# A change to a kernel

A Trainium2 kernel in raw Bass. Each change is traced through the code before it is run; then its result is given, and at the end why.

## The inputs

The reference program's inputs, by name, type and shape:

~~~text
x: float32 [1, 256, 1024]
ctx_4096: float32 [1, 4096, 1024]
L0_xattn_Wq: float32 [1536, 1024]
L0_xattn_Wk: float32 [384, 1024]
L0_xattn_Wv: float32 [384, 1024]
L0_xattn_Wo: float32 [1024, 1536]
L0_attn_w_q: float32 [1024, 1024]
L0_attn_w_k: float32 [1024, 1024]
L0_attn_w_v: float32 [1024, 1024]
L0_attn_w_out: float32 [1024, 1024]
L0_ffn_route_w: float32 [8, 1024]
L0_ffn_A: float32 [8, 16, 1024]
L0_ffn_Bw: float32 [8, 1024, 16]
L1_xattn_Wq: float32 [1024, 1024]
L1_xattn_Wk: float32 [1024, 256]
L1_xattn_Wv: float32 [1024, 256]
L1_xattn_Wo: float32 [1024, 1024]
L1_attn_Wq: float32 [1024, 1024]
L1_attn_Wk: float32 [1024, 256]
L1_attn_Wv: float32 [1024, 256]
L1_attn_Wo: float32 [1024, 1024]
L1_attn_cos: float32 [1024, 32]
L1_attn_sin: float32 [1024, 32]
L1_ffn_rmsnorm_weight: float32 [1024]
L1_ffn_Wg: float32 [2752, 1024]
L1_ffn_Wu: float32 [2752, 1024]
L1_ffn_Wd: float32 [1024, 2752]
~~~

## The kernel

This version passes the check below. Parts that the changes do not touch are left out, as marked.

~~~python
from collections import namedtuple
from contextlib import ExitStack
import numpy as np
import concourse.bass as bass
from concourse import mybir
F32 = mybir.dt.float32
F32R = mybir.dt.float32r
BF16 = mybir.dt.bfloat16
ALU = mybir.AluOpType
ACT = mybir.ActivationFunctionType
AX_X = mybir.AxisListType.X
P = 128
BANK = 512
ROUND = 12582912.0
QMAX = 127.0
T, D, CTX = 256, 1024, 4096
TT, KT = T // P, D // P
FF = 2752
# ... lines 19 to 21 left out
G0 = H0 // KV0
ROWS0 = H0 * HD0 // P
KV1, HD1, G1 = 8, 32, 4
S0 = CTX + T
NS0 = S0 // P
VW = P
V1W = KV1 * HD1
E_, R = 8, 16
SHARED = """x_in const_in scales_set ident_b_set small variance deviation xn_set
    panel_in0 panel_in1 panel_in2 panel_read unit_high unit_split unit_read row_made x_added x_stats""".split()
LATENT = """stage_in0 stage_in1 stage_in2 stage_in3 stage_in4 stage_in5 stage_in6 turned x_high_set x_split xnT_set wq_high_set wq_split q_made fourth_set q_high_set q_split
    w_high_set w_split c_high_set c_split made k_high_set v_high_set bank_read
    k_sent0 k_sent1 k_sent2 v0_sent0 v0_sent1 v1_sent0 v1_sent1 ones_set tops_turned top_high_set tops_split
    tops_placed q_low_sent q_low_in xnT_sent""".split()
WHOLE = """wf_in0 wf_in1 wf_in2 topped inverted inverse_sent0 inverse_sent1 inverse_in wt_in0 wt_in1 wt_in2 wt_in3 scaled shifted
    rounded spilled0 spilled1 spilled2 spilled3""".split()
CROSS = """kv_in0 kv_in1 kv_in2 kv_in3 key_ones scored exped low_set weighed raw_set acc_read normed out_high out_split""".split()
CAUSAL = """tables_in ones_set turned xnT_high_set xnT_split mask_set rot_read rot_done v_taken
    q_turned placed_act placed_dve k_turned kT_act kT_dve scored topped exped probs_turned moved_act moved_dve
    weighed o_set o_high_set o_split""".split()
SECOND = """k_in0 k_in1 rep_in0 rep_in1 rep_in2 rep_in3 q_in0 q_in1 v_in0 v_in1 ones_set turned xnT_set q_made
    q_high_set q_low_set max_made max_read neg_set neg_turned t_high_set tops_in scored exped added weighed summed
    q_panel_in upper_set products_read sums_read inverted normed shifted o_high_set o_split""".split()
# ... lines 45 to 51 stand in the diff
    def up(self, step=1):
        self.total += step
        return self.semaphore, step
    def at(self, n):
        return self.semaphore, self.base + n
    def now(self):
        return self.semaphore, self.total
def flags(kind, names, semaphores):
    return namedtuple(kind, names)(*[Flag(z) for z in semaphores[:len(names)]])
def follow(kind, names, earlier):
    own = flags(kind, names, [f.semaphore for f in earlier])
    for mine, before in zip(own, earlier):
        mine.total = mine.base = before.total
    return own
def panel_plan(a):
    plan = []
    def halved(name, rows, k, split):
        for half in range(2):
            for first in range(0, rows, 4):
                plan.append((a[name][half, :, first * BANK:(first + 4) * BANK], 4 * BANK, k, split))
    halved("wo0", ROWS0, P, True)
    for name in ("wq_a", "wk_a", "wv_a", "wo_a"):
        halved(name, KT, P, True)
# ... lines 75 to 85 left out
def build(nc, a, out):
# ... lines 87 to 102 left out
    with ExitStack() as ctx:
        def sb(stack, name, shape, dtype=F32, side="left"):
            return stack.enter_context(nc.sbuf_tensor(name, shape, dtype, side=side))
        def new(stage, names):
            return [ctx.enter_context(nc.semaphore(f"{stage}_{n}")) for n in names]
        psum = ctx.enter_context(nc.psum_tensor("psum", [P, 8, BANK], F32))
# ... lines 109 to 113 left out
        lora = flags("Lora", LORA, new("lora", LORA))
        ffn = flags("Ffn", FFN, new("ffn", FFN))
        x = sb(ctx, "x", [P, TT, D])
        ident = sb(ctx, "ident", [P, P])
        stats = sb(ctx, "stats", [P, TT, 2, 6])
# ... lines 119 to 124 left out
        def begin():
# ... lines 126 to 128 left out
            sp.dma_start(ident[:], a["ident"]).then_inc(*s.const_in.up(16))
            act.wait_ge(*s.const_in.at(16))
            act.activation(ident_b[:], ident[:], ACT.Copy).then_inc(*s.ident_b_set.up())
        def dve_moments():
            dve.wait_ge(*s.small.now())
            for t in range(TT):
                done = dve.bn_aggr(moments[:, t, :], stats[:, t].rearrange("p h s -> p (h s)"))
            done.then_inc(*s.small.up())
        def dve_variance(eps, factor=1.0):
            dve.wait_ge(*s.small.now())
            dve.tensor_scalar(tiny[:, 0, :], moments[:, :, 1], factor, eps, ALU.mult,
                              ALU.add).then_inc(*s.variance.up())
        def act_deviation(n):
            act.wait_ge(*s.variance.at(n))
            act.activation(tiny[:, 1, :], tiny[:, 0, :], ACT.Sqrt).then_inc(*s.deviation.up())
        def dve_inverse_root(n):
            v, sd, r, w = (tiny[:, i, :] for i in range(4))
            dve.wait_ge(*s.deviation.at(n))
            dve.reciprocal(r, sd).then_inc(*s.small.up())
            dve.wait_ge(*s.small.now())
            dve.tensor_tensor(w, v, r, ALU.mult).then_inc(*s.small.up())
            dve.wait_ge(*s.small.now())
            dve.tensor_tensor(w, w, r, ALU.mult).then_inc(*s.small.up())
            dve.wait_ge(*s.small.now())
            dve.tensor_scalar(w, w, -0.5, 1.5, ALU.mult, ALU.add).then_inc(*s.small.up())
            dve.wait_ge(*s.small.now())
# ... lines 155 to 165 stand in the diff
            for j in range(2):
                for t in range(TT):
                    k, at = 2 * i + j, (j * TT + t) * P
                    done = pe.transpose(psum[:, bank, at:at + P], src(t, slice(k * P, k * P + P)), ident[:])
            done.then_inc(*flag.up())
        def pe_turn_normed(n, src, first_bank, flag):
            for t in range(TT):
                pe.wait_ge(*s.xn_set.at(TT * (n - 1) + t + 1))
                for i in range(KT // 2):
                    for j in range(2):
                        k, at = 2 * i + j, (j * TT + t) * P
                        done = pe.transpose(psum[:, first_bank + i, at:at + P], src(t, slice(k * P, k * P + P)), ident[:])
                    if t == TT - 1:
                        done.then_inc(*flag.up())
        def bank_pair(bank):
            return psum[:, bank, :].rearrange("p (j n) -> p j n", j=2)
        plan = panel_plan(a)
        panels_in = (s.panel_in0, s.panel_in1, s.panel_in2)
        panel_stack, panel = ExitStack(), []
        unit_tiles = {}
        def unit_panel(u):
            return u // 2 if u < WO1 else PANEL_WO1 + (u - WO1) // 2
        def panel_unit(p):
# ... lines 189 to 202 left out
        def sp_panel(p):
            source, width, k, _ = plan[p]
            if p == WQ1 + 3:
                sp.dma_start(q_panel[0:k, 0:width], source).then_inc(*second.q_panel_in.up(16))
                return
            if p >= 3:
                if plan[p - 3][3]:
                    sp.wait_ge(*s.unit_split.at(panel_unit(p - 3) + 2))
                elif p - 3 < WQ1:
                    sp.wait_ge(*s.panel_read.at(p - 3 - ROUTE + 1))
                else:
                    sp.wait_ge(*second.q_made.at(4 if p - 3 < WQ1 + 2 else 8))
            sp.dma_start(panel[p % 3][0:k, 0:width], source).then_inc(*panels_in[p % 3].up(16))
# ... lines 216 to 219 left out
        def act_split(u):
# ... lines 221 to 224 left out
            act.activation(unit_pair(u)[0], unit_source(u), ACT.Copy).then_inc(*s.unit_high.up())
# ... lines 226 to 229 left out
        def pe_unit(u, k, stationary, banks, last, by_rows=False):
            high_w, low_w = unit_pair(u)
            pe.wait_ge(*s.unit_split.at(u + 1))
            for r, t in [(r, t) for t in range(TT) for r in range(2)] if by_rows else [(r, t) for r in range(2) for t in range(TT)]:
                at = slice(r * BANK, (r + 1) * BANK)
                high, low, ready = stationary[k + r]
                if ready and t == 0:
                    pe.wait_ge(*ready)
# ... lines 238 to 264 left out
        def dve_add_to_x(n, t, bank):
            block = x[:, t, n * BANK:(n + 1) * BANK]
            dve.tensor_tensor(block, psum[:, bank, :], block, ALU.add).then_inc(*s.x_added.up())
            dve.wait_ge(*s.x_added.now())
            dve.bn_stats(stats[:, t, n, :], block).then_inc(*s.small.up())
        def act_output(u0, per, ahead, upto):
            for u in range(2 * per):
                if u == per - 1:
                    act.activation(tiny[:, 7, 0:1], ident[:, 0:1], ACT.Sqrt)
                if u0 + u + ahead < upto:
                    act_split(u0 + u + ahead)
        def dve_output(nth, u0, per, ahead, upto, banks):
            for u in range(2 * per):
                if u % per == per - 1:
                    for t in range(TT):
# ... lines 280 to 283 left out
                        dve_add_to_x(u // per, t, banks[TT * (u // per) + t])
                if u0 + u + ahead < upto and u < 2 * per - 1:
                    dve_split(u0 + u + ahead)
        def dve_invert_row(rows, result, turned, few, read_flag, done_flag=s.small):
            n = rows.shape[-1]
            dve.transpose(turned, rows).then_inc(*read_flag.up())
            dve.wait_ge(*read_flag.now())
            dve.reciprocal(few, turned.rearrange("p (b j) -> p b j", j=32)[:, :, 0]).then_inc(*s.small.up())
# ... lines 292 to 296 left out
        class Whole:
            def __init__(self, q, blocks, rows, turned, inverses):
                self.q, self.blocks, self.rows, self.turned, self.inverses = q, blocks, rows, turned, inverses
# ... lines 300 to 314 left out
            def tile(self, r):
                n = r % len(self.turned)
                return self.turned[n], self.wt_in[n], self.spilled[n], r // len(self.turned)
            def turned_place(self, grid, z, i, m):
                return grid[:, 2 * m:2 * m + 2, i * BANK:i * BANK + self.width_of(z, i)]
            def dve_find_top(self, m):
# ... lines 321 to 323 left out
                n, slot = z * FT + tile, m % len(self.rows)
                top = w_parts[:, tile // 4, tile % 4, part:part + 1] if z == 2 else w_top[0:height, n:n + 1]
                dve.wait_ge(*self.wf_in[slot].at(16 * (m // len(self.rows) + 1)))
                dve.tensor_reduce(top, self.rows[slot][0:height, 0:cols], AX_X, ALU.max,
# ... lines 328 to 339 left out
            def pool_multiply(self, r):
                block, z, i, m = self.pairs[r]
                width = self.width_of(z, i)
                tile, wt_in, _, times = self.tile(r)
                both = tile[:, 0:2 * width].rearrange("p (z n) -> p z n", z=2)
# ... lines 345 to 347 left out
                pool.tensor_tensor(both, both,
                                   self.inverses[block % 2][:, 0:width].unsqueeze(1).broadcast_to([P, 2, width]),
                                   ALU.mult).then_inc(*self.q.scaled.up())
            def act_shift(self, r):
# ... lines 352 to 354 left out
                act.activation(tile[:, 0:2 * z], tile[:, 0:2 * z], ACT.Copy, bias=ROUND).then_inc(*self.q.shifted.up())
            def act_round(self, r):
# ... lines 357 to 359 left out
                act.activation(tile.bitcast(BF16)[:, 0:2 * z], tile[:, 0:2 * z], ACT.Copy,
# ... lines 361 to 367 left out
            def sp_load_rows(self, m):
# ... lines 369 to 371 left out
                slot, count = m % len(self.rows), len(self.rows)
                if m >= count:
                    sp.wait_ge(*self.q.topped.at(m - count + 1))
                sp.dma_start(self.rows[slot][0:height, 0:cols],
                             a[f"ffn_w{z}"][tile * P:tile * P + height, first:first + cols]).then_inc(
                                 *self.wf_in[slot].up(16))
            def sp_load_turned(self, r):
                _, z, i, m = self.pairs[r]
                tile, wt_in, spilled, times = self.tile(r)
                width = self.width_of(z, i)
                if times:
                    sp.wait_ge(*spilled.at(16 * times))
                sp.dma_start(tile[:, 0:2 * width].rearrange("p (z n) -> p z n", z=2),
                             self.turned_place(a[f"ffn_t{z}"].rearrange("(k p) n -> p k n", p=P), z, i, m)).then_inc(
                                 *wt_in.up(16))
            def sp_spill(self, r):
                _, z, i, m = self.pairs[r]
                tile, _, spilled, _ = self.tile(r)
                width = self.width_of(z, i)
                destination = (self.turned_place(qd_dram, z, i, m) if z == 2
                               else q_dram[z, i, :, 2 * m:2 * m + 2, 0:width])
                sp.wait_ge(*self.q.rounded.at(r + 1))
                sp.dma_start(destination, tile.bitcast(BF16)[:, 0:2 * width].rearrange(
# ... lines 395 to 400 left out
            def sp_load_inverses(self, block):
                n0, _ = self.row_columns(*self.blocks[block])
                width = self.width_of(*self.blocks[block])
# ... lines 404 to 406 left out
                sp.dma_start(self.inverses[block % 2][:, 0:width],
                             inverse_dram.rearrange("n p -> (n p)")[n0 * P:n0 * P + width].partition_broadcast(P)
# ... lines 409 to 418 left out
        def latent_stage():
# ... lines 420 to 422 left out
            rows = [sb(phase, f"wf_rows{i}", [P, D]) for i in range(3)]
            turned = [sb(phase, "wf_turned", [P, 2 * BANK])]
            xnT = sb(phase, "xnT_ab", [P, KT, T])
# ... lines 426 to 428 left out
            with ExitStack() as early:
# ... lines 430 to 433 left out
                with ExitStack() as first:
                    xn = sb(first, "xn_ab", [P, TT, D])
# ... lines 436 to 447 left out
            flat = xnT.rearrange("p k n -> p (k n)")
            turned += [staged[2][:, 0:2 * BANK], flat[:, 0:2 * BANK], flat[:, 2 * BANK:4 * BANK]]
# ... lines 450 to 472 left out
            whole = Whole(whole_b, [(0, 0), (1, 0), (2, 0), (0, 1), (1, 1), (2, 1)], rows, turned, inverses)
# ... lines 474 to 510 left out
            def tensor_program():
                pe.wait_ge(*s.const_in.at(16))
                pe_turn_normed(1, lambda t, ks: xn[:, t, ks], 0, b.turned)
# ... lines 514 to 531 left out
                for n in range(NCH):
# ... lines 533 to 535 left out
                    for what, i, j, k in chunk_steps(n):
# ... lines 537 to 565 left out
                        elif what == "vmm":
# ... lines 567 to 574 left out
                            for tokens, weights in ((high, w_high), (high, w_low), (low, w_high)):
                                for o, cols in outs[0:1] if latents else outs:
                                    last = pe.matmul(o, tokens[:, k, ts], weights[:, k, cols],
                                                     start=k == 0 and tokens is high and weights is w_high,
                                                     stop=k == KT - 1 and tokens is low)
# ... lines 580 to 585 left out
                pe.transpose(psum[0:32, 0, 0:P], neg_top0[:], ident[:]).then_inc(*b.tops_turned.up())
            def act_chunk(n, half):
# ... lines 588 to 592 left out
                tile, ready = arrived("c", 2 * n + half)
                act.wait_ge(*ready)
                src = tile[:, 0:4 * CH].rearrange("p (k n) -> p k n", k=4)
                act.activation(high, src, ACT.Copy).then_inc(*b.c_high_set.up())
# ... lines 597 to 610 left out
            def act_split_query(r):
                w, ready = arrived("q", r)
                act.wait_ge(*ready)
                if r >= 3:
                    act.wait_ge(*b.q_made.at(r - 2))
                act.activation(wq[r % 3][0][:], w[:, 0:KT * P], ACT.Copy).then_inc(*b.wq_high_set.up())
            def scalar_program():
                act_deviation(1)
                act_split_query(0)
                for i in range(KT // 2):
                    act.wait_ge(*b.turned.at(i + 1))
                    act.activation(x_high[:, 2 * i:2 * i + 2, :], bank_pair(i), ACT.Copy).then_inc(*b.x_high_set.up())
                act_split_query(1)
                act_split_query(2)
                for r in range(ROWS0):
# ... lines 626 to 628 left out
                    for what, k in beside[r]:
# ... lines 630 to 632 left out
                        w, ready = arrived("w", k)
                        act.wait_ge(*ready)
                        act.activation(w_high[:, k, :], w[:], ACT.Copy).then_inc(*b.w_high_set.up())
# ... lines 636 to 638 left out
                    act.activation(q_high[0:HD0, h * T:(h + 1) * T], src[0:HD0, :], ACT.Copy)
                    if i == 0 and kv >= 2:
                        act.wait_ge(*b.q_split.at(3 * kv - 3))
                    act.activation(fourth[kv % 2][32 * i:32 * i + 32, :], src[HD0:P, :],
                                   ACT.Copy).then_inc(*b.q_high_set.up())
                    if i == 2:
                        act.wait_ge(*b.q_high_set.at(r + 1))
                        act.activation(q_high[0:HD0, last * T:(last + 1) * T], fourth[kv % 2][:],
                                       ACT.Copy).then_inc(*b.fourth_set.up())
                turn, made = 0, 0
                for n in range(NCH):
# ... lines 650 to 652 left out
                    for what, i, j, k in chunk_steps(n):
# ... lines 654 to 662 left out
                        elif what == "k":
# ... lines 664 to 670 left out
                            act.activation(k_out[i][0][0:m, 0:tiles, :], src, ACT.Copy).then_inc(*b.k_high_set.up())
# ... lines 672 to 677 left out
                        elif what == "v":
# ... lines 679 to 684 left out
                            act.activation(v0_out[i][0][:, :, 0:HD0],
                                           psum[:, both[0], 0:KV0 * HD0].rearrange("p (h d) -> p h d", h=KV0),
                                           ACT.Copy).then_inc(*b.v_high_set.up())
                act.wait_ge(*b.tops_turned.at(1))
                act.activation(top_high[:], psum[0:32, 0, 0:P], ACT.Copy).then_inc(*b.top_high_set.up())
            def vector_program():
# ... lines 691 to 693 left out
                for t in range(TT):
                    for h in range(2):
                        dve.bn_stats(stats[:, t, h, :], x[:, t, h * BANK:(h + 1) * BANK]).then_inc(*s.small.up())
                dve_layernorm(1, [xn[:, t, :] for t in range(TT)])
# ... lines 698 to 701 left out
                for i in range(KT // 2):
                    dve.tensor_copy(xnT[:, 2 * i:2 * i + 2, :], bank_pair(i)).then_inc(*b.xnT_set.up())
# ... lines 704 to 796 left out
            def sync_program(some):
                nonlocal loaded, read
                def load(n):
                    what, i = order[n]
                    if earlier[n] is not None:
                        before, e = earlier[n]
                        if before == "q":
                            sp.wait_ge(*b.wq_split.at(e + 1))
                        elif before == "w":
# ... lines 806 to 914 left out
        def cross_stage():
# ... lines 916 to 980 left out
            def scalar_program():
# ... lines 982 to 990 left out
                def outputs_high(kv):
                    act.wait_ge(*c.normed.at(kv + 1))
                    act.activation(q_high[:, kv * G0 * T:kv * G0 * T + WIDE], raw[:, 0:WIDE],
                                   ACT.Copy).then_inc(*c.out_high.up())
                def take_raw(n):
                    kv = n // NS0
                    for half in range(2):
# ... lines 998 to 1001 left out
                        act.activation(raw[0:HD0, cols], psum[0:HD0, 4 + half, :], ACT.Copy).then_inc(*c.raw_set.up())
# ... lines 1003 to 1148 left out
        def causal_stage(name, f, norm, heads, kv_heads, hd, scale, interleaved, cos_dram, sin_dram, units, ahead, upto,
# ... lines 1150 to 1154 left out
            xn = sb(phase, f"xn_{name}", [P, TT, D])
# ... lines 1156 to 1174 left out
            before = s.x_added.total
# ... lines 1176 to 1182 left out
            def tensor_program():
# ... lines 1184 to 1186 left out
                def scores(h):
# ... lines 1188 to 1203 left out
                    for z, rows, bank in both:
                        pe.matmul(psum[:, bank, 0:P], qT[rows, z // per, 0:P], kT[rows, block, 0:P], start=False, stop=True,
                                  skip_group_check=True)
                    for z, rows, bank in both:
                        pe.matmul(psum[:, bank, P:3 * P], qT[rows, z // per, P:T], kT[rows, block, :], start=False,
                                  stop=True, skip_group_check=True).then_inc(*f.scored.up())
                def turn_probs(h):
# ... lines 1211 to 1213 left out
                    for i in range(3):
                        done = pe.transpose(psum[:, 4 + h % 2, i * P:(i + 1) * P],
                                            probs[h % 4][:, i * P:(i + 1) * P], ident[:])
# ... lines 1217 to 1239 left out
                pe_turn_normed(norm, lambda t, ks: xn[:, t, ks], 4, f.turned)
# ... lines 1241 to 1291 left out
            def scalar_program():
                def placed(i):
                    act.wait_ge(*f.q_turned.at(i + 1))
                    act.activation(qT[:, 2 * i:2 * i + 2, :], bank_pair(i), ACT.Copy).then_inc(*f.placed_act.up())
                def split(u):
                    if u < upto:
                        act_split(u)
                act_deviation(norm)
                for i in range(KT // 2):
                    act.wait_ge(*f.turned.at(i + 1))
                    act.activation(xnT_high[:, 2 * i:2 * i + 2, :], bank_pair(4 + i),
                                   ACT.Copy).then_inc(*f.xnT_high_set.up())
                if ahead == 3:
                    split(u_q + 2)
                act.wait_ge(*f.tables_in.at(48))
                act.activation(mask_b[:], mask, ACT.Copy).then_inc(*f.mask_set.up())
                for u in range(8):
                    split(u_q + u + ahead)
                if wide:
                    for u in range(8):
                        split(u_k + u + ahead)
# ... lines 1313 to 1316 left out
                    for u in range(8):
                        split(units[2] + u + ahead)
                        if u % 4 == 3:
                            act.wait_ge(*s.unit_read.at(units[2] + u + 1))
                            for t in range(TT):
                                act.activation(v[:, t, u // 4 * BANK:(u // 4 + 1) * BANK],
                                               psum[:, u // 4 * 2 + t, :], ACT.Copy).then_inc(*f.v_taken.up())
                else:
                    for u in range(4):
                        split(u_k + u + ahead)
# ... lines 1327 to 1329 left out
                    for t in range(TT):
                        act.activation(v[:, t, :], psum[:, 6 + t, 0:KW], ACT.Copy).then_inc(*f.v_taken.up())
                    placed(2)
                for i in range(0, KW // P // 2, 2):
                    act.wait_ge(*f.k_turned.at(i + 1))
                    act.activation(kT[:, 2 * i:2 * i + 2, :], bank_pair(4 + i), ACT.Copy).then_inc(*f.kT_act.up())
                beside()
                for h in range(0, heads + 6, 2):
                    if 0 <= h - 4 < heads:
# ... lines 1339 to 1342 left out
                        act.activation(probsT[m % 8][:], psum[:, 4, 0:3 * P], ACT.Copy).then_inc(*f.moved_act.up())
# ... lines 1344 to 1353 left out
                    if h >= 6 and (h - 4) % per == 0:
                        n = (h - 4) // per - 1
                        act.wait_ge(*f.o_set.at(n + 1))
                        act.activation(oT_high[:, n, :], o[:, n % 2, :], ACT.Copy).then_inc(*f.o_high_set.up())
                act_output(u_o, KT // 2, ahead, upto)
            def vector_program():
# ... lines 1360 to 1387 left out
                def split(u):
                    if u < upto:
                        dve_split(u)
# ... lines 1391 to 1400 left out
                dve_layernorm(norm, [xn[:, t, :] for t in range(TT)])
# ... lines 1402 to 1407 left out
                if ahead == 3:
                    split(u_q + 2)
                for u in range(8):
                    split(u_q + u + ahead)
# ... lines 1412 to 1414 left out
                if wide:
                    for u in range(8):
                        split(u_k + u + ahead)
# ... lines 1418 to 1424 left out
                    for u in range(8):
                        split(units[2] + u + ahead)
                else:
                    for u in range(4):
                        split(u_k + u + ahead)
# ... lines 1430 to 1468 left out
            def sync_program():
                sp.wait_ge(*s.x_added.at(before))
# ... lines 1471 to 1484 left out
        REP = 1024
# ... lines 1486 to 1497 left out
        def sp_load_keys(kv):
            rows, k = slice(kv * HD1, (kv + 1) * HD1), k_rows[kv % 2]
            if kv >= 2:
                sp.wait_ge(*second.scored.at(2 * NS1 * (kv - 1)))
            for first, source in ((0, k1_high), (HD1, k1_high), (2 * HD1, k1_low)):
                sp.dma_start(k[first:first + HD1, :].bitcast(F32), source[rows, :]).then_inc(*k_in[kv % 2].up(16))
        HALVED = 16 + 2
        def halves_of(quads):
            return quads + min(quads, HALVED)
        def sp_load_four(kv, piece):
            rows, at = slice(kv * HD1, (kv + 1) * HD1), slice(piece * REP, (piece + 1) * REP)
            if kv:
                sp.wait_ge(*second.max_made.at(halves_of(16 * (kv - 1) + 4 * (piece + 1))))
            for g in range(G1):
                sp.dma_start(k_four[piece][g * HD1:(g + 1) * HD1, :].bitcast(F32),
                             k1_high[rows, at]).then_inc(*rep_in[piece].up(16))
        def sp_load_values(pair):
            if pair >= 2:
                sp.wait_ge(*second.weighed.at(NS1 // 2 * 2 * (pair - 1)))
            sp.dma_start(v_pair[pair % 2][:],
                         v1_dram[:, :, pair * 2 * HD1:(pair + 1) * 2 * HD1]).then_inc(*v_in[pair % 2].up(16))
        def lora_stage():
            phase = ExitStack()
            xn = probs[:, 0:2, :]
            xnT = probs[:, 2:4, :].rearrange("p a (k n) -> p (a k) n", n=T)
            rank = sb(phase, "rank", [P, E_])
            chosen = sb(phase, "chosen", [P, TT, 2, E_])
            best = sb(phase, "best", [P, TT, 2])
            hidden = sb(phase, "hidden_e", [P, TT, E_ * R])
            hiddenT = sb(phase, "hiddenT_e", [P, T])
            width = E_ + E_ * R
# ... lines 1529 to 1553 stand in the diff
                            done.then_inc(*lora.lora_made.up())
            def scalar_program():
                act_deviation(3)
                for i in range(0, KT // 2, 2):
# ... lines 1558 to 1565 stand in the diff
                    dve.wait_ge(*lora.turned.at(i + 1))
                    dve.tensor_copy(xnT[:, 2 * i:2 * i + 2, :], bank_pair(4 + i)).then_inc(*lora.xnT_dve.up())
# ... lines 1568 to 1574 stand in the diff
                    dve.wait_ge(*s.small.now())
                    dve.scalar_tensor_tensor(out=ranks, in0=product[:, 0:E_], scalar=top, in1=rank[:],
                                             op0=ALU.is_equal, op1=ALU.mult).then_inc(*s.small.up())
                    dve.wait_ge(*s.small.now())
                    dve.tensor_reduce(first, ranks, AX_X, ALU.max).then_inc(*s.small.up())
                    dve.wait_ge(*s.small.now())
                    dve.tensor_scalar(weights, ranks, first, top, ALU.is_equal, ALU.mult).then_inc(*s.small.up())
                    dve.wait_ge(*s.small.now())
                    dve.tensor_tensor(hidden[:, t, :].rearrange("p (e r) -> p e r", r=R),
# ... lines 1584 to 1593 stand in the diff
                for piece in range(CTX // REP):
                    sp_load_four(0, piece)
                sp_load_keys(0)
                sp_load_values(0)
                sp_panel(WQ1 + 3)
                sp_panel(WQ1 + 1)
                sp_panel(WQ1 + 2)
            sync_program()
            vector_program()
            scalar_program()
            tensor_program()
            phase.close()
        lora_stage()
        def second_stage():
            f = second
            phase = attn1
            q_nat_high = sb(phase, "q_nat_high", [P, KV1, T], F32R)
            q_nat_low = sb(phase, "q_nat_low", [P, KV1, T], F32R)
            q_rows = [sb(phase, f"q_rows{i}", [3 * HD1 + 1, G1 * T], F32R) for i in range(2)]
            added = [sb(phase, f"added{i}", [P, G1 * T]) for i in range(4)]
            ones = sb(phase, "ones_f", [P, HD1])
            odd = sb(phase, "odd_f", [2 * HD1, G1 * T])
            inverse = sb(phase, "inverse_f", [2 * HD1, BANK])
# ... lines 1617 to 1626 left out
            xn_parts = [probs[:, t, :] for t in range(TT)]
            xnT_parts = [probs[:, 2 + i, :] for i in range(2)]
            before = s.x_added.total
# ... lines 1630 to 1641 left out
            def tensor_program():
                quads = 0
                def maxima():
# ... lines 1645 to 1655 left out
                    for g in range(G1):
# ... lines 1657 to 1660 left out
                        rows = slice(g * HD1, (g + 1) * HD1)
                        done = pe.matmul(psum[:, MAXIMA + g, :], q_nat_high[rows, kv, t * P:(t + 1) * P],
                                         k_four[piece][rows, at:at + BANK], start=True, stop=True)
                    done.then_inc(*f.max_made.up())
                    quads += 1
                def turn_tops(kv):
                    pe.wait_ge(*f.neg_set.at(kv + 1))
                    pe.transpose(psum[0:G1 * TT, MAXIMA, 0:P], neg_top1[:], ident[:]).then_inc(*f.neg_turned.up())
# ... lines 1669 to 1721 left out
                pe_turn_normed(4, lambda t, ks: xn_parts[t][:, ks], 4, f.turned)
# ... lines 1723 to 1772 left out
            def scalar_program():
                def tops(kv):
# ... lines 1775 to 1777 left out
                    act.activation(t_high[:], psum[0:G1 * TT, MAXIMA, 0:P], ACT.Copy).then_inc(*f.t_high_set.up())
                def soften(n, between=None):
                    if n >= 6:
                        act.wait_ge(*f.weighed.at(n // 2 - 2))
                        act.wait_ge(*f.added.at(n // 2 - 2))
                    for half in range(2):
                        if half and between is not None:
                            tops(between)
                        act.wait_ge(*f.scored.at(2 * n + half + 1))
                        act.activation(probs[:, n % 6, half * BANK:(half + 1) * BANK], psum[:, half, :], ACT.Exp,
                                       scale=scale).then_inc(*f.exped.up())
                def upper(kv, bank):
                    at = (bank - PRODUCTS) * BANK
                    if bank == PRODUCTS:
                        act.wait_ge(*f.weighed.at(PER * (kv + 1)))
                        if kv:
                            act.wait_ge(*f.normed.at(kv))
                    else:
                        act.wait_ge(*f.summed.at(PER * (kv + 1)))
                    act.activation(odd[:, at:at + BANK], psum[64:128, bank, :], ACT.Copy).then_inc(*f.upper_set.up())
                def move_output(kv, g):
                    if g == 0:
                        act.wait_ge(*f.normed.at(kv + 1))
                        if kv:
                            act.wait_ge(*f.o_split.at(kv))
                    act.activation(o_raw[g * HD1:(g + 1) * HD1, :],
                                   inverse[g // 2 * HD1:(g // 2 + 1) * HD1, g % 2 * T:(g % 2 + 1) * T],
                                   ACT.Copy).then_inc(*f.shifted.up())
# ... lines 1806 to 1812 stand in the diff
                                   ACT.Copy).then_inc(*f.xnT_set.up())
                for kv in range(KV1):
                    act.wait_ge(*f.q_made.at(kv + 1))
                    act.activation(q_nat_high[:, kv, :], psum[:, kv % 4, 0:T], ACT.Copy).then_inc(*f.q_high_set.up())
                tops(0)
                soften(0)
                soften(1)
                unit = WO1
                for pair in range(PAIRS):
                    kv, p = divmod(pair, PER)
                    if kv and p == 2:
                        upper(kv - 1, SUMS)
                    if pair + 1 < PAIRS:
                        soften(2 * pair + 2)
                    if p == PER - 1:
                        upper(kv, PRODUCTS)
                    if pair + 1 < PAIRS:
                        soften(2 * pair + 3, kv + 1 if p == 12 and kv + 1 < KV1 else None)
                    if kv and 7 <= p < 7 + G1:
                        move_output(kv - 1, p - 7)
                    elif kv and p == 7 + G1:
                        outputs_high(kv - 1)
                    if pair >= ahead_from and unit < WO1 + 2:
# ... lines 1836 to 1844 left out
            def vector_program():
                quads = 0
                def maxima():
                    nonlocal quads
                    kv, chunk, t = quad_of(quads)
                    quads += 1
                    parts = ((0, 2), (2, 4)) if quads <= HALVED else ((0, 4),)
                    for first, end in parts:
                        dve.wait_ge(*f.max_made.at(halves_of(quads) - (end < G1)))
                        dve.tensor_reduce(top1[:, first:end, t, chunk], psum[:, MAXIMA + first:MAXIMA + end, :], AX_X,
                                          ALU.max).then_inc(*f.max_read.up())
                    if quads % QUADS == 0:
                        dve.wait_ge(*f.max_read.now())
                        if kv:
                            dve.wait_ge(*f.neg_turned.at(kv))
                        dve.tensor_reduce(neg_top1[:], top1[:].rearrange("p g t c -> p (g t) c"), AX_X, ALU.max,
                                          negate=True).then_inc(*f.neg_set.up())
                def total(kv, bank, flag):
                    at = slice((bank - PRODUCTS) * BANK, (bank - PRODUCTS + 1) * BANK)
                    dve.wait_ge(*f.upper_set.at(2 * kv + bank - PRODUCTS + 1))
                    dve.tensor_tensor(odd[:, at], psum[0:64, bank, :], odd[:, at], ALU.add).then_inc(*flag.up())
                def invert(kv, half):
                    rows = slice(half * HD1, (half + 1) * HD1)
                    dve.wait_ge(*f.sums_read.at(kv + 1))
                    if kv:
# ... lines 1870 to 1876 stand in the diff
                    dve.wait_ge(*f.q_high_set.at(kv + 1))
                    dve.tensor_tensor(q_nat_low[:, kv, :], psum[:, kv % 4, 0:T], q_nat_high[:, kv, :].bitcast(F32),
                                      ALU.subtract).then_inc(*f.q_low_set.up())
                while quads < QUADS + 2:
                    maxima()
                unit = WO1
                for pair in range(PAIRS):
                    kv, p = divmod(pair, PER)
                    if p == PER - 1:
                        total(kv, PRODUCTS, f.products_read)
                    if kv and p == 2:
                        total(kv - 1, SUMS, f.sums_read)
                    while quads < quads_by(pair, 1):
                        maxima()
                    if kv and p in (3, 5):
                        invert(kv - 1, p // 2 - 1)
                    if pair >= ahead_from and unit < WO1 + 2:
                        dve_split(unit)
                        unit += 1
                total(KV1 - 1, SUMS, f.sums_read)
                invert(KV1 - 1, 0)
                invert(KV1 - 1, 1)
                dve_output(3, WO1, KT // 2, 2, WQ_B + 2, (0, 1, 4, 5))
# ... lines 1900 to 1926 left out
            def sync_program():
                def load_queries(kv):
# ... lines 1929 to 1932 left out
                    for g in range(G1):
                        rows, at = slice(g * HD1, (g + 1) * HD1), slice(g * T, (g + 1) * T)
                        for first, source in ((0, q_nat_high), (HD1, q_nat_low), (2 * HD1, q_nat_high)):
                            sp.dma_start(q[first:first + HD1, at].bitcast(F32),
                                         source[rows, kv, :].bitcast(F32)).then_inc(*q_in[kv % 2].up(16))
# ... lines 1938 to 1981 left out
        def pe_turn_scales():
            pe.transpose(psum[0:NQ, 7, 0:P], w_scale[:], ident[:]).then_inc(*ffn.scales_turned.up())
        def act_copy_scales():
            act.wait_ge(*ffn.scales_turned.at(1))
            act.activation(ws_turned[:], psum[0:NQ, 7, 0:P], ACT.Copy).then_inc(*ffn.scales_copied.up())
        def sp_chunk(i):
            width = min(BANK, FF - i * BANK)
            for which in range(2):
                tile = gate_up[i % 3][:, which, 0:KT * width].rearrange("p (k n) -> p k n", n=width)
                sp.dma_start(tile, q_dram[which, i, :, :, 0:width]).then_inc(*chunk_in[i % 3].up(16))
# ... lines 1992 to 2007 left out
        def whole_number_stage():
            phase = ExitStack()
            xn = sb(phase, "xn_h", [P, TT, D])
# ... lines 2011 to 2023 left out
            before = s.x_added.total
# ... lines 2025 to 2031 left out
            def tensor_program():
                def turn_rows(t):
# ... lines 2034 to 2037 left out
                    done.then_inc(*ffn.turned.up())
                def gate_and_up(n):
                    i, t, width, gate_bank, up_bank = shape_of(n)
# ... lines 2041 to 2047 left out
                    for which, bank in ((0, gate_bank), (1, up_bank)):
                        for k in range(KT):
                            done = pe.matmul(psum[:, bank, 0:width], intsT[:, k, t * P:(t + 1) * P],
                                             gate_up[i % 3][:, which, k * width:(k + 1) * width], start=k == 0,
                                             stop=k == KT - 1)
                        done.then_inc(*ffn.made.up())
                def turn_hidden(t):
                    for first in pieces:
                        bank = psum[:, first // 8 + 4 * t, :].bitcast(BF16).rearrange("p (k n) -> p k n", n=P)
                        pe.wait_ge(*ffn.hid_set.at(len(pieces) * t + first // 8 + 1))
                        for k in range(first, min(first + 8, FT)):
                            rows = min(P, FF - k * P)
                            done = pe.transpose(bank[0:rows, k - first, :], hid_i[t][:, k * P:k * P + rows], ident_b[:])
                        done.then_inc(*ffn.hid_turned.up())
                def project(t):
                    for n in range(2):
# ... lines 2064 to 2070 left out
                        for k in range(FT):
                            if n == 0 and k % 8 == 0:
                                pe.wait_ge(*ffn.hid_copied.at(len(pieces) * t + k // 8 + 1))
                            rows = min(P, FF - k * P)
                            done = pe.matmul(psum[:, bank, :], hid_T[t][0:rows, k * P:(k + 1) * P],
                                             down[0:rows, k, n * BANK:(n + 1) * BANK], start=k == 0,
# ... lines 2077 to 2087 left out
            def scalar_program():
# ... lines 2089 to 2092 left out
                def settle_hidden(t):
                    for first in pieces:
                        at = slice(first * P, min(FF, (first + 8) * P))
                        act.wait_ge(*ffn.hid_rounded.at(len(pieces) * t + first // 8 + 1))
                        act.activation(hid_i[t][:, at], hid[:, t, at], ACT.Copy, bias=-ROUND).then_inc(*ffn.hid_set.up())
                act_deviation(6)
                for t in range(TT):
                    act.wait_ge(*ffn.x_rounded.at(t + 1))
                    act.activation(ints[:, t, :], xn[:, t, :], ACT.Copy, bias=-ROUND).then_inc(*ffn.ints_set.up())
                    act.wait_ge(*ffn.turned.at(t + 1))
                    act.activation(intsT[:, :, t * P:(t + 1) * P],
                                   psum[:, 1 + 6 * t, :].bitcast(BF16).rearrange("p (k n) -> p k n", n=P),
                                   ACT.Copy).then_inc(*ffn.intsT_set.up())
# ... lines 2106 to 2110 left out
            def vector_program():
                def mix(n):
                    i, t, width, gate_bank, up_bank = shape_of(n)
                    at = slice(i * BANK, i * BANK + width)
                    gate, up, sc = g_part[n % 2][:, 0:width], u_part[n % 2][:, 0:width], x_scale[:, t:t + 1]
# ... lines 2116 to 2118 left out
                    dve.scalar_tensor_tensor(out=gate, in0=psum[:, gate_bank, 0:width], scalar=sc, in1=ws_g[:, at],
                                             op0=ALU.mult, op1=ALU.mult).then_inc(*ffn.gate_scaled.up())
                    dve.wait_ge(*ffn.made.at(2 * n + 2))
                    dve.scalar_tensor_tensor(out=up, in0=psum[:, up_bank, 0:width], scalar=sc, in1=ws_u[:, at],
# ... lines 2123 to 2154 left out
                def finish_rows(t):
                    for n in range(2):
                        at = slice(n * BANK, (n + 1) * BANK)
                        dve.wait_ge(*ffn.product_made.at(2 * t + n + 1))
                        dve.scalar_tensor_tensor(out=xn[:, t, at], in0=psum[:, 3 + 4 * n, :],
# ... lines 2160 to 2162 left out
                        dve.tensor_tensor(x[:, t, at], xn[:, t, at], x[:, t, at], ALU.add).then_inc(*ffn.out_set.up())
# ... lines 2164 to 2166 left out
                for t in range(TT):
                    most, sc, factor, inv = (z[:, t:t + 1] for z in (largest, x_scale, x_factor, x_inverse))
                    dve.scalar_tensor_tensor(out=xn[:, t, :], in0=x[:, t, :], scalar=moments[:, t, 0:1], in1=gain[:],
                                             op0=ALU.subtract, op1=ALU.mult).then_inc(*s.small.up())
                    dve.wait_ge(*s.small.now())
                    dve.tensor_reduce(most, xn[:, t, :], AX_X, ALU.max,
# ... lines 2173 to 2184 left out
                    dve.tensor_scalar(xn[:, t, :], xn[:, t, :], factor, ROUND, ALU.mult,
# ... lines 2186 to 2195 left out
            def sync_program():
                sp.wait_ge(*s.x_added.at(before))
# ... lines 2198 to 2217 left out
def layouts(i):
    c = np.ascontiguousarray
    P_, KT = 128, 8
    def tiled(w, width):
        k, n = w.shape
        return c(w.reshape(k // P_, P_, n // width, width).transpose(2, 1, 0, 3).reshape(n // width, P_, -1))
    def in_sets(w):
        return w.reshape(2, 4, 4, 32, 1024).transpose(0, 2, 1, 3, 4).reshape(1024, 1024)
    a = {"x": i["x"], "ident": np.eye(P_, dtype=np.float32)}
# ... lines 2227 to 2272 left out
~~~

## The check

Each version is built for the chip and then run in the instruction-level simulator with its race detector on. The run must end, and the outputs must be finite and agree with the reference within bounds. A version can fail by a data race, a semaphore race, a deadlock, NaN or inf, wrong values, a read of memory that it has not written, or a refusal by the build. The simulator fills memory that was never written with NaN and refuses most reads of bytes that still belong to an earlier tile.

## Change 1, to the kernel above

~~~diff
--- before.py
+++ after.py
@@ -45,7 +45,7 @@
 FFN = """gain_in scales_turned scales_copied scales_sent scales_in chunk_in0 chunk_in1 chunk_in2 down_in x_rounded
     ints_set turned intsT_set made gate_scaled gate_bent up_scaled mixed hid_rounded hid_set hid_turned
     hid_copied product_made product_scaled out_set out_sent""".split()
-LORA = "rank_in turned xnT_act xnT_dve routed hidden_turned hiddenT_set lora_made lora_read".split()
+LORA = "rank_in turned xnT_act xnT_dve routed hidden_turned hiddenT_set lora_made lora_read rows_measured".split()
 class Flag:
     def __init__(self, semaphore):
         self.semaphore, self.total, self.base = semaphore, 0, 0
@@ -155,11 +155,13 @@
             dve.tensor_tensor(r, r, w, ALU.mult).then_inc(*s.small.up())
             dve.wait_ge(*s.small.now())
             return r
-        def dve_layernorm(n, xn):
+        def dve_layernorm(n, xn, rows=None):
             dve_moments()
             dve_variance(1e-5)
             r = dve_inverse_root(n)
             for t in range(TT):
+                if rows is not None:
+                    dve.wait_ge(*s.x_added.at(rows - TT + 1 + t))
                 dve.tensor_scalar(xn[t], x[:, t, :], moments[:, t, 0:1], r[:, t:t + 1],
                                   ALU.subtract, ALU.mult).then_inc(*s.xn_set.up())
         def pe_turn(src, bank, i, flag):
@@ -1529,25 +1531,28 @@
             route_w, lora_w = panel[ROUTE % 3], panel[LORA_B % 3]
             before = s.x_added.total
             def tensor_program():
+                for t, n, ready in ((0, 0, before - 3), (0, 1, before - 1), (1, 0, before - 1), (1, 1, before)):
+                    pe.wait_ge(*s.x_added.at(ready))
+                    pe.matmul(psum[:, 2 * t + n, :], ident[:], x[:, t, n * BANK:(n + 1) * BANK], start=True, stop=False)
                 pe_turn_normed(3, lambda t, ks: xn[:, t, ks], 4, lora.turned)
                 pe.wait_ge(*lora.xnT_act.at(2))
                 pe.wait_ge(*lora.xnT_dve.at(2))
                 pe.wait_ge(*panels_in[ROUTE % 3].at(16 * (ROUTE // 3 + 1)))
                 for k in range(KT):
                     for t in range(TT):
-                        done = pe.matmul(psum[:, t, 0:width], xnT[:, k, t * P:t * P + P],
+                        done = pe.matmul(psum[:, 4 + t, 0:width], xnT[:, k, t * P:t * P + P],
                                          route_w[:, k * width:(k + 1) * width], start=k == 0, stop=k == KT - 1)
                 done.then_inc(*s.panel_read.up())
                 pe.wait_ge(*lora.routed.at(TT))
                 for t in range(TT):
-                    done = pe.transpose(psum[:, 2, t * P:(t + 1) * P], hidden[:, t, :], ident[:])
+                    done = pe.transpose(psum[:, 6, t * P:(t + 1) * P], hidden[:, t, :], ident[:])
                 done.then_inc(*lora.hidden_turned.up())
                 pe.wait_ge(*lora.hiddenT_set.at(1))
                 pe.wait_ge(*panels_in[LORA_B % 3].at(16 * (LORA_B // 3 + 1)))
-                for n in range(2):
-                    for t in range(TT):
-                        done = pe.matmul(psum[:, 4 + 2 * n + t, :], hiddenT[:, t * P:(t + 1) * P],
-                                         lora_w[:, n * BANK:(n + 1) * BANK], start=True, stop=True)
+                for t in range(TT):
+                    for n in range(2):
+                        done = pe.matmul(psum[:, 2 * t + n, :], hiddenT[:, t * P:(t + 1) * P],
+                                         lora_w[:, n * BANK:(n + 1) * BANK], start=False, stop=True)
                         if n == 1 and t == 1:
                             done.then_inc(*s.panel_read.up())
                         else:
@@ -1558,8 +1563,14 @@
                     act.wait_ge(*lora.turned.at(i + 1))
                     act.activation(xnT[:, 2 * i:2 * i + 2, :], bank_pair(4 + i), ACT.Copy).then_inc(*lora.xnT_act.up())
                 act.wait_ge(*lora.hidden_turned.at(1))
-                act.activation(hiddenT[:], psum[:, 2, 0:T], ACT.Copy).then_inc(*lora.hiddenT_set.up())
+                act.activation(hiddenT[:], psum[:, 6, 0:T], ACT.Copy).then_inc(*lora.hiddenT_set.up())
                 act.activation(tiny[:, 7, 0:1], ident[:, 0:1], ACT.Sqrt)
+                for t in range(TT):
+                    if t:
+                        act_deviation(4)
+                    act.wait_ge(*lora.rows_measured.at(t + 1))
+                    act.activation(x[:, t, :], psum[:, 2 * t:2 * t + 2, :].rearrange("p a n -> p (a n)"),
+                                   ACT.Copy).then_inc(*s.x_added.up())
             def vector_program():
                 dve_layernorm(3, [xn[:, t, :] for t in range(TT)])
                 for i in range(1, KT // 2, 2):
@@ -1568,7 +1579,7 @@
                 for t in range(TT):
                     top, first = best[:, t, 0:1], best[:, t, 1:2]
                     ranks, weights = chosen[:, t, 0, :], chosen[:, t, 1, :]
-                    product = psum[:, t, 0:width]
+                    product = psum[:, 4 + t, 0:width]
                     dve.wait_ge(*s.panel_read.at(1))
                     dve.wait_ge(*lora.rank_in.at(16))
                     dve.tensor_reduce(top, product[:, 0:E_], AX_X, ALU.max).then_inc(*s.small.up())
@@ -1584,10 +1595,12 @@
                                       product[:, E_:width].rearrange("p (e r) -> p e r", r=R),
                                       weights.unsqueeze(2).broadcast_to([P, E_, R]),
                                       ALU.mult).then_inc(*lora.routed.up())
-                for n in range(2):
-                    for t in range(TT):
-                        dve.wait_ge(*(s.panel_read.at(2) if n == 1 and t == 1 else lora.lora_made.at(2 * n + t + 1)))
-                        dve_add_to_x(n, t, 4 + 2 * n + t)
+                for t in range(TT):
+                    for n in range(2):
+                        dve.wait_ge(*(s.panel_read.at(2) if n == 1 and t == 1 else lora.lora_made.at(2 * t + n + 1)))
+                        done = dve.bn_stats(stats[:, t, n, :], psum[:, 2 * t + n, :])
+                    done.then_inc(*lora.rows_measured.up())
+                dve.wait_ge(*lora.rows_measured.at(TT))
             def sync_program():
                 sp.wait_ge(*s.x_added.at(before))
                 sp.dma_start(rank[:], a["rank"]).then_inc(*lora.rank_in.up(16))
@@ -1806,7 +1819,6 @@
                 def outputs_high(kv):
                     act.wait_ge(*f.shifted.at(4 * kv + 4))
                     act.activation(oT_high[:, kv, :], o_raw[:], ACT.Copy).then_inc(*f.o_high_set.up())
-                act_deviation(4)
                 for i in range(KT // 2):
                     act.wait_ge(*f.turned.at(i + 1))
                     act.activation(xnT_parts[i // 2][:, i % 2 * 2 * T:(i % 2 + 1) * 2 * T], psum[:, 4 + i, :],
@@ -1870,7 +1882,7 @@
                         dve.wait_ge(*f.shifted.at(4 * kv))
                     dve.wait_ge(*s.small.now())
                     dve_invert_row(odd[rows, BANK:2 * BANK], inverse[rows, :], sums[:], few[:], s.small, f.inverted)
-                dve_layernorm(4, xn_parts)
+                dve_layernorm(4, xn_parts, before)
                 for kv in range(KV1):
                     for _ in range(2 if kv else 0):
                         maxima()
~~~

### Trace

1. The diff in order.
 - `LORA` gains `rows_measured`, one semaphore.
 - `dve_layernorm` gains `rows`, a per-row wait on `s.x_added`.
 - Lora PE: four seed matmuls put `x` in banks 0 to 3; the route products move from banks 0,1 to 4,5; the hidden transposes move from bank 2 to 6; the lora products move from banks 4 to 7 to banks 0 to 3 with `start=False`, row by row.
 - Lora ACT: reads bank 6, then copies banks 2t, 2t+1 into `x[:, t, :]`, incrementing `x_added`, with `act_deviation(4)` between rows.
 - Lora DVE: `product` at bank 4+t; `dve_add_to_x` becomes `bn_stats` on PSUM.
 - Second stage: ACT loses `act_deviation(4)`; DVE passes `before` as `rows`.

2. New semaphore. The printed name lists hold about 18 shared, 40 latent, 19 whole, 14 cross, 25 causal, 36 second, 26 ffn and 10 lora, near 190, and `follow` reuses semaphores. The Trainium skill gives the 256 on the core, of which some are reserved. This likely closes.

3. Seed values. `pe.matmul(psum[:, 2 * t + n, :], ident[:], x[:, t, ...], start=True, stop=False)` computes ident.T @ x = x, fp32 into one 512-column bank, 128 partitions. `ident` was awaited on PE by `const_in.at(16)` in the latent stage. Operands are SBUF, output PSUM: legal.

4. Are the `x` blocks complete when seeded? `dve_output` calls `dve_add_to_x(u // per, t, ...)` for n=0 t=0,1 and then n=1 t=0,1, so the counts are before-3, before-2, before-1, before. Seed (t0,n0) waits for before-3; (t0,n1) for before-1, its own count; (t1,n0) waits for before-1, above its before-2; (t1,n1) waits for before. All are covered.

5. Could a seed overwrite a bank that DVE has not yet read? The reader takes `banks[TT * (u // per) + t]`. The bank tuple of the stage in front of lora is in omitted lines. With 0,1,2,3, bank 0 is read by before-3, bank 1 by before-2 (seed waits for before-1), bank 2 by before-1 (equal), bank 3 by before (equal). With the printed tuple of the second stage, (0,1,4,5), banks 0 and 1 are read earlier still. Nothing printed shows a conflicting tuple. Score and probability reads of those banks precede the output products that PE itself issues after them.

6. Do other matmuls disturb the open groups? The Trainium skill says `first_mm` clears bits of the bank holding its output only, on the quadrants it writes. Between seed and lora product PE writes banks 4 to 7 (turns), 4,5 (route) and 6 (hidden). Banks 0 to 3 keep all bits set over 512 columns, so `start=False` adds over exactly the seeded region. Each bank has one group, started before it is continued.

7. Route products in banks 4,5, 136 columns. The turns filled banks 4 to 7; ACT copies 4 and 6, DVE copies 5 and 7. PE waits `xnT_act.at(2)` and `xnT_dve.at(2)` before the first route matmul, so all four are evacuated. DVE reads 4+t only after `panel_read.at(1)`. The transposes into bank 6 come after `routed.at(2)`; ACT reads bank 6 after `hidden_turned`. No bank has two engines at once.

8. Lora products: PE order t0n0, t0n1, t1n0, t1n1, giving `lora_made` 1, 2, 3 and then `panel_read` 2. DVE waits `lora_made.at(2 * t + n + 1)` = 1, 2, 3 and `panel_read.at(2)` for the last. The counts match. While DVE reads bank 0, PE may write bank 1: different banks.

9. `rows_measured` is raised on n=1 of each row: 1, 2. The n=0 `bn_stats` is earlier on the same strict-FIFO DVE queue, and `dve.wait_ge(*lora.rows_measured.at(TT))` waits for the last one before `bn_aggr` reads `stats`. `s.small` no longer covers these writes, but that wait does. The old stats readers were ordered by `small` waits in layernorm 3.

10. ACT copy. For t=0 it waits `rows_measured` 1, then reads banks 0,1 while DVE reads 2,3. For t=1 it waits `rows_measured` 2. PE has finished banks 0,1 by then, since DVE waited for them. Writing `x[:, 0, :]` against the seed read by PE and the layernorm 3 read by DVE: both precede the lora products and `bn_stats`, hence the increment. The shape is [P, 1024] on both sides.

11. Deadlock between `act_deviation(4)` and DVE? ACT after row 0 waits `variance.at(4)`. DVE raises that in `dve_layernorm(4)` from `stats` alone, after `rows_measured` 2, which needs nothing from ACT's row copies. Then Sqrt raises `deviation`, DVE goes on to the inverse root, then waits for `x_added`. ACT copies row 1 with no further DVE need. No cycle appears.

12. Counts in `dve_layernorm(4, xn_parts, before)`. The second stage's `before` is lora's total plus 2. Row 0 waits `before - 2 + 1 + 0` = lora total + 1; row 1 waits lora total + 2. ACT increments in that order. Mixed incrementers: ACT raises `x_added` only after DVE's earlier increments and after PE's waits. SP's lora wait precedes the rank DMA, which DVE awaits through `rank_in` before routing, so it too precedes. DVE's later increments follow its own wait on ACT's.

13. Reuse afterwards. The second stage's query products use banks `kv % 4`. PE must first pass `xn_set` for row 1, which DVE raises after `x_added` row 1, so ACT has finished banks 2,3. The row 0 turns enter banks 4 to 7, whose last readers (DVE products, ACT `hiddenT`, DVE's copy of bank 7) precede the lora matmuls. `probs` slots 0,1 are rewritten after lora's turns, through `rows_measured`. Freed lora tiles were last read before the last row was measured.

14. `dve_add_to_x` in the second output reads `x`, written by ACT; DVE has already waited for both increments. In that output the order of `now()` counts stays consistent, as totals are read at build time.

15. The riskiest new access is the seed into banks 0 to 3 while the previous stage's additions finish; the `ready` counts of step 5 order it for the expected tuples, with the exact tuple unseen. The ACT write of `x` is closed by `rows_measured` and the row waits in layernorm 4. No fault was found, so a pass is forecast.

Verdict before the run: it passes the check (chance of passing: 86 in 100).

### Result

The version passed the check. It also gave the right result on a Trainium2 chip.

## Why change 1 passed

A near version failed with a data race:

~~~text
PsumBankConflict: PSUM bank conflict (core 0): Activation READ(psum) and the earlier DVE READ(psum) both use PSUM bank 0, partitions 0-31, and nothing orders them: the earlier instruction is DVE instruction #985 and engine Activation is only synchronized with DVE instructions through #984.
Prior Instruction I-13031 : DVE BNStats wait:S[lora_lora_made]>=1 out=[dt.float32@stats_set:[[24, 128], [1, 6]]] in=[dt.float32@psum_set:[[4096, 128], [1, 512]]]  update:S[shared_small]++1
[cut]
~~~

From that version to this one (the hunks that bear on the fault; 4 others are left out):

~~~diff
--- before.py
+++ after.py
@@ -1569,5 +1567,7 @@
                 act.activation(tiny[:, 7, 0:1], ident[:, 0:1], ACT.Sqrt)
                 for t in range(TT):
-                    act.wait_ge(*(s.panel_read.at(2) if t else lora.lora_made.at(2)))
+                    if t:
+                        act_deviation(4)
+                    act.wait_ge(*lora.rows_measured.at(t + 1))
                     act.activation(x[:, t, :], psum[:, 2 * t:2 * t + 2, :].rearrange("p a n -> p (a n)"),
                                    ACT.Copy).then_inc(*s.x_added.up())
@@ -1599,5 +1599,7 @@
                     for n in range(2):
                         dve.wait_ge(*(s.panel_read.at(2) if n == 1 and t == 1 else lora.lora_made.at(2 * t + n + 1)))
-                        dve.bn_stats(stats[:, t, n, :], psum[:, 2 * t + n, :]).then_inc(*s.small.up())
+                        done = dve.bn_stats(stats[:, t, n, :], psum[:, 2 * t + n, :])
+                    done.then_inc(*lora.rows_measured.up())
+                dve.wait_ge(*lora.rows_measured.at(TT))
             def sync_program():
                 sp.wait_ge(*s.x_added.at(before))
~~~

The easiest place to break was the hand-off of banks 0 to 3 from DVE's statistics to ACT's copy into `x`. Both engines read the same PSUM banks. The version orders them: `done.then_inc(*lora.rows_measured.up())` stands on the n=1 `bn_stats` of each row, and ACT executes `act.wait_ge(*lora.rows_measured.at(t + 1))` before reading banks 2t and 2t+1.

The near version had ACT wait on PE only: `act.wait_ge(*(s.panel_read.at(2) if t else lora.lora_made.at(2)))`. DVE's `bn_stats` raised only `s.small`, which ACT did not await there. The message shows this: DVE BNStats, waiting on `lora_made` >= 1 and reading 512 columns, against an Activation READ of bank 0, with Activation synchronized with DVE only through #984, one short of #985. The message states the rule, and the Trainium skill's PSUM page agrees: two engines reading one bank and quadrant at once collide, reads against reads included.

Moving `act_deviation(4)` between the rows also works: DVE raises `variance` from `stats` after `rows_measured.at(TT)`, without needing ACT's row copies.

The trace in hindsight. The forecast was right. Step 10 decided it, with step 9: ACT waits for `rows_measured` before reading the banks that DVE measures. Step 15 named another access, the seed, as riskiest; the near run failed on the ACT copy instead.

Step 4 holds: recounting `dve_add_to_x` gives before-3, before-2, before-1, before, and each seed's wait covers its block. One clause of step 5 is wrong without effect: with (0,1,4,5), banks 0 and 1 are read at the same counts as with (0,1,2,3), before-3 and before-2, not "earlier still".

Step 5 rested on the left-out bank tuple of the stage before lora; the pass settles that doubt for the simulator, and the chip run gave the right result.

To carry over. When a change makes a second engine read a PSUM bank that another engine also reads, check that its wait covers the other reader's last read and not only the matmul that filled the bank.
